# Splitting the late node batch into pieces and hand-ordering the Vector engine's last three edge groups

A Trainium2 kernel in raw Bass, reviewed for correctness before it was run.

## The reference

~~~python
import numpy as np
import jax
import jax.numpy as jnp
def _softmax(x, axis=-1):
    return jax.nn.softmax(x, axis=axis)
def _gelu(x):
    return jax.nn.gelu(x, approximate=True)
def _silu(x):
    return jax.nn.silu(x)
def _sigmoid(x):
    return jax.nn.sigmoid(x)
def _layernorm(x, axis=-1, eps=1e-05):
    m = jnp.mean(x, axis=axis, keepdims=True)
    v = jnp.var(x, axis=axis, keepdims=True)
    return (x - m) / jnp.sqrt(v + eps)
def _scatter_add(tgt, idx, src, axis=0):
    return tgt.at[idx].add(src)
def _segment_sum(src, seg, n):
    return jax.ops.segment_sum(src, seg, n)
kernel_name = 'mk_gps_d1_gnn_r32_d2af82'
def setup_inputs(seed: int=0):
    np.random.seed(seed)
    _w = jnp.asarray
    def _rec_inputs():
        import jax
        import jax.numpy as jnp
        _gk = jax.random.key(seed)
        x = -0.0003713 + 1 * jax.random.normal(jax.random.fold_in(_gk, 1), (3125, 256), jnp.float32)
        _s = jax.random.randint(jax.random.fold_in(_gk, 2), (25000,), 0, 3125, jnp.int32)
        _d = jax.random.randint(jax.random.fold_in(_gk, 3), (25000,), 0, 3125, jnp.int32)
        _loop = jnp.arange(3125, dtype=jnp.int32)
        src = jnp.concatenate([_s, _d, _loop])
        dst = jnp.concatenate([_d, _s, _loop])
        _o = jnp.argsort(dst, stable=True)
        src = src[_o]
        dst = dst[_o]
        return (x, src, dst)
    x, src, dst = _rec_inputs()
    def _L0_gnn_setup():
        import jax, jax.numpy as jnp
        import numpy as np
        N = 50000
        E = 25000
        HEADS = 4
        C = 64
        IN = 256
        NEG_SLOPE = 0.2
        def _gat_forward(x, edge_index, W, att_src, att_dst, bias):
            n = x.shape[0]
            h = (x @ W).reshape(n, HEADS, C)
            loop = jnp.arange(n, dtype=edge_index.dtype)
            src = jnp.concatenate([edge_index[0], loop])
            dst = jnp.concatenate([edge_index[1], loop])
            a_src = jnp.einsum('nhc,hc->nh', h, att_src)
            a_dst = jnp.einsum('nhc,hc->nh', h, att_dst)
            logits = a_src[src] + a_dst[dst]
            logits = jnp.where(logits >= 0, logits, NEG_SLOPE * logits)
            seg_max = jax.ops.segment_max(logits, dst, num_segments=n)
            seg_max = jnp.where(jnp.isfinite(seg_max), seg_max, 0.0)
            ex = jnp.exp(logits - seg_max[dst])
            denom = jax.ops.segment_sum(ex, dst, num_segments=n)
            alpha = ex / (denom[dst] + 1e-16)
            msgs = alpha[:, :, None] * h[src]
            out = jax.ops.segment_sum(msgs, dst, num_segments=n)
            out = out.reshape(n, HEADS * C) + bias
            return jax.nn.relu(out)
        key = jax.random.key(seed)
        k = jax.random.split(key, 6)
        x = jax.random.normal(k[0], (N, IN), dtype=jnp.float32)
        edge_index = jax.random.randint(k[1], (2, E), 0, N, dtype=jnp.int64)
        W = jax.random.normal(k[2], (IN, HEADS * C), dtype=jnp.float32) * (1.0 / np.sqrt(IN))
        att_src = jax.random.normal(k[3], (HEADS, C), dtype=jnp.float32) * (1.0 / np.sqrt(C))
        att_dst = jax.random.normal(k[4], (HEADS, C), dtype=jnp.float32) * (1.0 / np.sqrt(C))
        bias = jax.random.normal(k[5], (HEADS * C,), dtype=jnp.float32) * 0.02
        return {'x': x, 'edge_index': edge_index, 'W': W, 'att_src': att_src, 'att_dst': att_dst, 'bias': bias}
    _L0_gnn_all = _L0_gnn_setup()
    _L0_gnn_in = {k: v for k, v in _L0_gnn_all.items() if k in ('W', 'att_src', 'att_dst', 'bias')}
    del _L0_gnn_all
    def _L0_mix_setup():
        import jax, jax.numpy as jnp
        import numpy as np
        HEADS = 4
        DIM_HEAD = 32
        key = jax.random.key(seed)
        k1, k2, k3 = jax.random.split(key, 3)
        B, L, D = (16, 256, 256)
        hidden = HEADS * DIM_HEAD
        x = jax.random.normal(k1, (B, L, D), dtype=jnp.float32)
        W_qkv = jax.random.normal(k2, (D, 3 * hidden), dtype=jnp.float32) * D ** (-0.5)
        W_out = jax.random.normal(k3, (hidden, D), dtype=jnp.float32) * hidden ** (-0.5)
        b_out = jnp.zeros((D,), dtype=jnp.float32)
        return {'x': x, 'W_qkv': W_qkv, 'W_out': W_out, 'b_out': b_out}
    _L0_mix_all = _L0_mix_setup()
    _L0_mix_in = {k: v for k, v in _L0_mix_all.items() if k in ('W_qkv', 'W_out', 'b_out')}
    del _L0_mix_all
    def _L0_ffn_setup():
        import jax, jax.numpy as jnp
        import numpy as np
        TOP_K = 2
        key = jax.random.key(seed)
        ks = jax.random.split(key, 4)
        B, L, D, H, E = (8, 128, 256, 1024, 8)
        s = 0.02
        return {'x': jax.random.normal(ks[0], (B, L, D), jnp.float32), 'Wg': jax.random.normal(ks[1], (D, E), jnp.float32) * s, 'bg': jnp.zeros((E,), jnp.float32), 'W1': jax.random.normal(ks[2], (E, D, H), jnp.float32) * s, 'b1': jnp.zeros((E, H), jnp.float32), 'W2': jax.random.normal(ks[3], (E, H, D), jnp.float32) * s, 'b2': jnp.zeros((E, D), jnp.float32)}
    _L0_ffn_all = _L0_ffn_setup()
    _L0_ffn_in = {k: v for k, v in _L0_ffn_all.items() if k in ('Wg', 'bg', 'W1', 'b1', 'W2', 'b2')}
    del _L0_ffn_all
    return {'x': x, 'src': src, 'dst': dst, 'L0_gnn_W': _L0_gnn_in['W'], 'L0_gnn_att_src': _L0_gnn_in['att_src'], 'L0_gnn_att_dst': _L0_gnn_in['att_dst'], 'L0_gnn_bias': _L0_gnn_in['bias'], 'L0_mix_W_qkv': _L0_mix_in['W_qkv'], 'L0_mix_W_out': _L0_mix_in['W_out'], 'L0_mix_b_out': _L0_mix_in['b_out'], 'L0_ffn_Wg': _L0_ffn_in['Wg'], 'L0_ffn_bg': _L0_ffn_in['bg'], 'L0_ffn_W1': _L0_ffn_in['W1'], 'L0_ffn_b1': _L0_ffn_in['b1'], 'L0_ffn_W2': _L0_ffn_in['W2'], 'L0_ffn_b2': _L0_ffn_in['b2']}
def reference(x, src, dst, L0_gnn_W, L0_gnn_att_src, L0_gnn_att_dst, L0_gnn_bias, L0_mix_W_qkv, L0_mix_W_out, L0_mix_b_out, L0_ffn_Wg, L0_ffn_bg, L0_ffn_W1, L0_ffn_b1, L0_ffn_W2, L0_ffn_b2):
    import jax
    import jax.numpy as jnp
    def _L0_gnn_ref(x, edge_index, W, att_src, att_dst, bias):
        import jax, jax.numpy as jnp
        import numpy as np
        N = 50000
        E = 25000
        HEADS = 4
        C = 64
        IN = 256
        NEG_SLOPE = 0.2
        def _gat_forward(x, edge_index, W, att_src, att_dst, bias):
            n = x.shape[0]
            h = (x @ W).reshape(n, HEADS, C)
            loop = jnp.arange(n, dtype=edge_index.dtype)
            src = jnp.concatenate([edge_index[0], loop])
            dst = jnp.concatenate([edge_index[1], loop])
            a_src = jnp.einsum('nhc,hc->nh', h, att_src)
            a_dst = jnp.einsum('nhc,hc->nh', h, att_dst)
            logits = a_src[src] + a_dst[dst]
            logits = jnp.where(logits >= 0, logits, NEG_SLOPE * logits)
            seg_max = jax.ops.segment_max(logits, dst, num_segments=n)
            seg_max = jnp.where(jnp.isfinite(seg_max), seg_max, 0.0)
            ex = jnp.exp(logits - seg_max[dst])
            denom = jax.ops.segment_sum(ex, dst, num_segments=n)
            alpha = ex / (denom[dst] + 1e-16)
            msgs = alpha[:, :, None] * h[src]
            out = jax.ops.segment_sum(msgs, dst, num_segments=n)
            out = out.reshape(n, HEADS * C) + bias
            return jax.nn.relu(out)
        return _gat_forward(x, edge_index, W, att_src, att_dst, bias)
    def _L0_mix_ref(x, W_qkv, W_out, b_out):
        import jax, jax.numpy as jnp
        import numpy as np
        HEADS = 4
        DIM_HEAD = 32
        B, L, D = x.shape
        scale = DIM_HEAD ** (-0.5)
        qkv = jnp.einsum('bld,df->blf', x, W_qkv)
        qkv = qkv.reshape(B, L, 3, HEADS, DIM_HEAD)
        q = jnp.transpose(qkv[:, :, 0], (0, 2, 1, 3)) * scale
        k = jax.nn.softmax(jnp.transpose(qkv[:, :, 1], (0, 2, 1, 3)), axis=2)
        v = jnp.transpose(qkv[:, :, 2], (0, 2, 1, 3))
        context = jnp.einsum('bhld,bhle->bhde', k, v)
        out = jnp.einsum('bhde,bhld->bhle', context, q)
        out = jnp.transpose(out, (0, 2, 1, 3)).reshape(B, L, HEADS * DIM_HEAD)
        return jnp.einsum('blf,fd->bld', out, W_out) + b_out
    def _L0_ffn_ref(x, Wg, bg, W1, b1, W2, b2):
        import jax, jax.numpy as jnp
        import numpy as np
        TOP_K = 2
        B, L, D = x.shape
        E = W1.shape[0]
        xf = x.reshape(-1, D)
        gate_logits = xf @ Wg + bg
        top_w, top_i = jax.lax.top_k(gate_logits, TOP_K)
        top_w = jax.nn.softmax(top_w, axis=-1)
        w_dense = jnp.sum(jax.nn.one_hot(top_i, E, dtype=xf.dtype) * top_w[..., None], axis=1)
        out = jnp.zeros_like(xf)
        for e in range(E):
            h = jax.nn.gelu(xf @ W1[e] + b1[e], approximate=False)
            out = out + w_dense[:, e:e + 1] * (h @ W2[e] + b2[e])
        return out.reshape(B, L, D)
    edge_index = jnp.stack([src, dst])
    xn = _layernorm(x, axis=-1)
    x = x + _L0_gnn_ref(xn, edge_index, L0_gnn_W, L0_gnn_att_src, L0_gnn_att_dst, L0_gnn_bias) + _L0_mix_ref(xn[None], L0_mix_W_qkv, L0_mix_W_out, L0_mix_b_out)[0]
    x = x + _L0_ffn_ref(_layernorm(x, axis=-1)[None], L0_ffn_Wg, L0_ffn_bg, L0_ffn_W1, L0_ffn_b1, L0_ffn_W2, L0_ffn_b2)[0]
    return x
_drawn_inputs = setup_inputs
def setup_inputs(seed=0):
    import zlib
    import numpy as np
    out = dict(_drawn_inputs(seed))
    spreads = {'L0_mix_b_out': (0.0, 0.1),
     'L0_ffn_bg': (0.0, 0.1),
     'L0_ffn_b1': (0.0, 0.312),
     'L0_ffn_b2': (0.0, 0.1)}
    factors = {'L0_gnn_bias': 3.17}
    for name, (base, spread) in spreads.items():
        noise = np.random.default_rng([zlib.crc32(name.encode()), seed]).standard_normal(out[name].shape)
        drawn = base * np.exp(spread * noise) if base else spread * noise
        out[name] = jnp.asarray(drawn.astype(out[name].dtype))
    for name, factor in factors.items():
        out[name] = (out[name] * factor).astype(out[name].dtype)
    return out
~~~

## The kernel before

This version passed the check below.

Parts that the change does not touch are left out, as marked.

~~~python
from contextlib import ExitStack
from functools import partial
import concourse.bass as bass
from concourse import mybir
F32 = mybir.dt.float32
I32 = mybir.dt.int32
U32 = mybir.dt.uint32
ALU = mybir.AluOpType
ACT = mybir.ActivationFunctionType
AX = mybir.AxisListType
P = 128
N = 3125
D = 256
NT = -(-N // P)
NPAD = NT * P
LAST = N - (NT - 1) * P
KD = D // P
HEADS = 4
C = D // HEADS
ROW = D + HEADS
HID = 128
DH = HID // HEADS
E = 53125
ET = -(-E // P)
EQ = ET // 4
NB = NT
HALF = P // 2
KEYS = 2
G = 4
RING = 8
NGRP = ET // G
NW = 2 * NB + 1
MAXPASS = NB + 2
NX = 8
FF = 1024
KF = FF // P
NCHOICE = 2 * NT
UT = (2 * N + NX * (P - 1)) // P
MINPAIRS = -(-2 * N // (2 * P))
SPARE = P
UNROLL = 5
NR = NT // UNROLL
CONSTS = 4
WARM = 14
LOADS = ((0, 2), (2, 5), (5, 10), (10, 15), (15, 20), (20, 25))
XN = 5
MIX_FROM, MIX_STEP = 12, 2
BATCHES = ((0, 4), (4, 8), (8, 12), (12, 16), (16, 20), (20, 23), (23, 25))
INSIDE = 5
SLACK = 11
KGRP = -(-NT // G)
PLACES = 4
FAR = 3e38
EPS = 1e-5
SLOPE = 0.2
QSCALE = float(DH) ** -0.5
assert UT % 2 == 0 and ET % 4 == 0 and NT % UNROLL == 0 and NGRP % RING == 0 and MIX_FROM + MIX_STEP * (NT - 1) < NGRP and EQ == NGRP <= P and NPAD <= HALF * (NW - 1) < 4095
def flat(ap):
    return ap.rearrange("p a b -> p (a b)")
def ahead(n):
    return n + UNROLL
def from_one(n):
    return n + 1
def from_two(n):
    return n + 2
def from_ring(n):
    return n + RING
def complete_after(high):
    return min(4 * (high - 1) + SLACK, NGRP - 1)
def turning_steps():
    mixes = {MIX_FROM + MIX_STEP * t for t in range(NT)}
    turns, gates = {}, {}
    for k in range(INSIDE):
        low, high = BATCHES[k]
        s = complete_after(high) + 11
        for t in range(low, high):
            while s in mixes:
# ... lines 78 to 80 left out
        gates[s + 1] = k
    return turns, gates
TURNS, GATES = turning_steps()
class Chain:
# ... lines 85 to 89 left out
def graph_layer(nc, x, src, dst, w_gat, att_src, att_dst, gat_bias, w_qkv, w_out, b_out,
                w_gate, b_gate, w1, b1, w2, b2, out):
    h_table = nc.dram_tensor("h_table", (NPAD, ROW), F32, kind="Internal").ap()
    key_table = nc.dram_tensor("key_table", (NGRP, G * P), F32, kind="Internal").ap()
    xn_table = nc.dram_tensor("xn_table", (NPAD, D), F32, kind="Internal").ap()
    with ExitStack() as whole:
        def sem(name):
            return whole.enter_context(nc.semaphore(name))
        def sb(scope, name, shape, dtype=F32):
            return scope.enter_context(nc.sbuf_tensor(name, shape, dtype))
        bank = [whole.enter_context(nc.psum_tensor(f"bank{k}", [P, 512], F32)) for k in range(8)]
# ... lines 101 to 133 left out
        pool3 = sem("pool3")
        xn_stored = [sem(f"xn_stored{k}") for k in range(2)]
        out_started = sem("out_started")
        with ExitStack() as scope:
# ... lines 138 to 154 left out
            def part(width):
                at = taken[0]
                taken[0] = at + width
                assert taken[0] <= (NX - 2) * KF * D
                return front[:, at:at + width]
            kk = part(NT * HID).rearrange("p (t c) -> p t c", t=NT)
            vv = part(NT * (HID + 1)).rearrange("p (t c) -> p t c", t=NT)
# ... lines 162 to 195 left out
            ctx, ctxT = att_w[:, 0, 0:HID], att_w[:, 0, HID:2 * HID]
            x_mixed = front[:, 0:NT * D].rearrange("p (t d) -> p t d", t=NT)
            after_vv = NT * (2 * HID + 1)
            xnT2 = front[:, after_vv:after_vv + G * D].rearrange("p (s d) -> p s d", s=G)
            after_b_o = after_vv + KD * (D + 2 * HEADS) + KD * 2 * HID + 2 * D + KD * D + D
            xn2 = front[:, after_b_o:after_b_o + 2 * G * D].rearrange("p (a s d) -> p a s d", a=2, s=G)
            xnT2_last = one_hot[:, 0, :, :].rearrange("p a b -> p (a b)")
            halves = att_w[0:1, 1, 0:2 * NGRP].rearrange("p (s h) -> p s h", h=2).bitcast(I32)
# ... lines 204 to 210 left out
            kv_in = sem("kv_in")
            x_in = [sem(f"x_in{b}") for b in range(len(LOADS))]
            edges_in = sem("edges_in")
            x_padded = sem("x_padded")
# ... lines 215 to 261 left out
            ADS, SUMS = len(ad_bank), len(sum_bank)
            def lanes(r):
                return ad_bank[r % ADS][:, 128:128 + P]
            def spare_of(r):
                return ad_bank[r % ADS][:, 256:512]
            def gates_at(r):
                return ad_bank[r % ADS][:, 32:32 + G * NX].rearrange("p (t e) -> p t e", e=NX)
            def mixed_tile(s):
                t = (s - MIX_FROM) // MIX_STEP if (s - MIX_FROM) % MIX_STEP == 0 else -1
                return t if 0 <= t < NT else None
            def alpha(r):
                return ad_bank[r % ADS][:, 64:64 + G * HEADS].rearrange("p (j h) -> p j h", j=G)
            self_alpha = bank[7][:, 384:384 + NT * HEADS].rearrange("p (t h) -> p t h", t=NT)
            gate_in = sem("gate_in")
            den_ready = sem("den_ready")
            scaled = sem("scaled")
            mixed = sem("mixed")
            x_step = sem("x_step")
            stats2_ready = sem("stats2_ready")
            moments2_ready = sem("moments2_ready")
            std2_ready = sem("std2_ready")
            rstd2_ready = sem("rstd2_ready")
            shift2_ready = sem("shift2_ready")
            xn2_ready = sem("xn2_ready")
            turned2 = sem("turned2")
            xn2T_ready = sem("xn2T_ready")
            gated = sem("gated")
            needed_ready = sem("needed_ready")
            eps_made = sem("eps_made")
            ident_made = sem("ident_made")
            other_product = sem("other_product")
            def ready_of(k, offset):
                return complete_after(BATCHES[k][1]) + 1 + offset
            win_step = sem("win_step")
            local_step = sem("local_step")
            windows_ready = sem("windows_ready")
            gather_done = [sem(f"gather_done{r}") for r in range(RING)]
            hot_ready = sem("hot_ready")
            keys_ready = sem("keys_ready")
            keys_stored = sem("keys_stored")
            key_in = [sem(f"key_in{k}") for k in range(KEYS)]
            row_step = sem("row_step")
            key_off = sem("key_off")
            hotT_ready = sem("hotT_ready")
            ad_ready = sem("ad_ready")
            logit_step = sem("logit_step")
            logits_ready = sem("logits_ready")
            exp_ready = sem("exp_ready")
            weighted = sem("weighted")
            summed = sem("summed")
            added = sem("added")
            ctx_ready = sem("ctx_ready")
            sum_ready = sem("sum_ready")
            w_qT_ready = sem("w_qT_ready")
# ... lines 316 to 321 left out
            with nc.Block() as block:
                @block.sync
                def _(sp):
                    rows = x[0:(NT - 1) * P, :].rearrange("(t p) d -> p t d", p=P)
                    def load_x(b):
                        low, high = LOADS[b][0], min(LOADS[b][1], NT - 1)
                        sp.dma_start(xs[:, low:high, :], rows[:, low:high, :]).then_inc(x_in[b], 16)
                    load_x(0)
# ... lines 330 to 335 left out
                    for j, edge in ((0, src), (1, dst)):
# ... lines 337 to 339 left out
                        sp.dma_start(edge_i[full:full + 1, j, 0:E - full * 4 * P],
                                     edge[full * 4 * P:E].rearrange("(q e) -> q e", q=1)).then_inc(edges_in, 16)
                    for b in range(3, len(LOADS)):
                        load_x(b)
                    sp.wait_ge(x_padded, 1)
                    sp.dma_start(xs[0:LAST, NT - 1, :], x[(NT - 1) * P:N, :]).then_inc(x_in[len(LOADS) - 1], 16)
                    sp.dma_start(w_kv, w_qkv[:, HID:3 * HID].rearrange("(k p) n -> p k n", p=P)).then_inc(kv_in, 16)
                    sp.dma_start(w_q, w_qkv[:, 0:HID].rearrange("(k p) n -> p k n", p=P)).then_inc(kv_in, 16)
                    sp.dma_start(w_o, w_out).then_inc(kv_in, 16)
                    sp.dma_start(b_o[0:1, :], b_out.rearrange("(a d) -> a d", a=1)).then_inc(kv_in, 16)
                    sp.dma_start(w_g, w_gate.rearrange("(k p) e -> p k e", p=P)).then_inc(gate_in, 16)
                    sp.dma_start(b_g, b_gate.partition_broadcast(P)).then_inc(gate_in, 16)
                    for t in range(NT):
                        sp.wait_ge(h_copied, t + 1)
                        sp.dma_start(h_table[t * P:(t + 1) * P, :], acc[:, t, 0:ROW]).then_inc(h_stored, 16)
                    sp.wait_ge(passes_ready, 1)
                    passes = sp.value_load(passes_i[0:1, 0:1], min_val=1, max_val=MAXPASS)
                    sp.sem_inc(out_started, 1)
                    for k in range(2):
                        sp.sem_inc(xn_stored[k], 1)
                    def keep_x(c, k):
                        low, high = BATCHES[k]
                        sp.wait_ge(x_step, c * len(BATCHES) + k + 1)
                        sp.sem_inc(waited, 1)
                        stop = min(high, NT - 1)
                        sp.dma_start(out[low * P:stop * P, :].rearrange("(t p) d -> p t d", p=P),
                                     x_mixed[:, low:stop, :]).then_inc(out_started, 16)
                        if high == NT:
                            sp.dma_start(out[(NT - 1) * P:N, :], x_mixed[0:LAST, NT - 1, :]).then_inc(out_started, 16)
                    def keep_xn(c, k):
                        low, high = BATCHES[k]
                        sp.wait_ge(xn2_ready, c * NT + high)
                        sp.sem_inc(waited, 1)
                        sp.dma_start(xn_table[low * P:high * P, :].rearrange("(t p) d -> p t d", p=P),
                                     xn2[:, k % 2, 0:high - low, :]).then_inc(xn_stored[k % 2], 16)
                    def step(c, n, s, r, ahead):
                        for k in range(INSIDE):
                            if s == ready_of(k, 9):
                                keep_x(c, k)
                            if s == ready_of(k, 13):
                                keep_xn(c, k)
                        sp.wait_ge(hotT_ready, n + 1)
                        sp.sem_inc(waited, 1)
                        sp.dma_start(keys[:, r % KEYS, :], key_table[bass.ds(s, 1), :].partition_broadcast(P)).then_inc(key_in[r % KEYS], 16)
# ... lines 384 to 395 left out
                def _(pool):
# ... lines 397 to 410 left out
                    pool.memset(vv[:, :, HID:HID + 1], 1.0).then_inc(consts, 1)
                    for k in range(len(BATCHES)):
                        from_group = 0 if k == 0 else complete_after(BATCHES[k - 1][1]) + 1
                        pool.memset(needed[:, from_group:complete_after(BATCHES[k][1]) + 1],
                                    float(P * BATCHES[k - 1][1] if k else 0)).then_inc(needed_ready, 1)
                    pool.sem_inc(summed, RING)
                    pool.sem_inc(hotT_ready, KEYS)
# ... lines 418 to 459 left out
                def _(act):
# ... lines 461 to 469 left out
                    def normalise(t):
                        b = [low for low, high in LOADS].index(t) if t in [low for low, high in LOADS] else None
                        if b is not None:
                            act.wait_ge(shift_ready, b + 1)
                        if t >= XN:
                            act.wait_ge(turned, t - XN + 1)
                        act.activation(xn[:, t % XN, :], xs[:, t, :], ACT.Identity, bias=shift_col[:, t:t + 1],
                                       scale=rstd[:, t:t + 1]).then_inc(xn_ready, 1)
                    def keep(t):
                        act.wait_ge(turned, t + 1)
# ... lines 480 to 494 left out
                    def keep_k(g):
                        act.wait_ge(k_summed, g + 1)
                        n = min(G, NT - g * G)
                        act.activation(flat(kk[:, g * G:g * G + n, :]), bank[g % 4][:, 0:n * HID], ACT.Copy).then_inc(k_copied, 1)
                    def keep_v(g):
                        act.wait_ge(v_summed, g + 1)
                        n = min(G, NT - g * G)
                        act.activation(vv[:, g * G:g * G + n, 0:HID], bank[4 + g % 2][:, 0:n * HID].rearrange("p (k c) -> p k c", k=n),
                                       ACT.Copy).then_inc(v_copied, 1)
# ... lines 504 to 531 left out
                    def hotT(n, r):
                        act.wait_ge(key_off, n + 1)
                        act.activation(one_hotT[:, r % 2, :, :].rearrange("p a b -> p (a b)"), keys[:, r % KEYS, :], ACT.Relu,
                                       bias=ones[:, 0:1], scale=-1.0).then_inc(hotT_ready, 1)
                    def key_count(n, r):
                        return (n - r % KEYS) * (16 // KEYS) + 16
                    def deviation(c, k):
                        low, high = BATCHES[k]
                        act.wait_ge(moments2_ready, c * NT + high)
                        act.activation(rstd[:, low:high], moments[:, low:high, 1], ACT.Sqrt, bias=eps_col[:, :]).then_inc(std2_ready, 1)
                    def normalise_again(c, k, part):
                        low, high = BATCHES[k]
                        act.wait_ge(shift2_ready, c * len(BATCHES) + k + 1)
                        for t in range(low + 2 * part, min(low + 2 * part + 2, high)):
                            act.activation(xn2[:, k % 2, t - low, :], x_mixed[:, t, :], ACT.Identity, bias=shift2_col[:, t:t + 1],
                                           scale=rstd[:, t:t + 1]).then_inc(xn2_ready, 1)
                    def exps(n, s, r):
                        act.wait_ge(logits_ready, n + 1)
# ... lines 550 to 558 left out
                        act.activation(gathered[:, r, :, D:ROW], z[:, r % 2, :, :], ACT.Exp).then_inc(exp_ready, 1)
                    def step(c, n, s, r, ahead):
                        if ahead >= 4:
                            off(n + 4, s, r + 4)
# ... lines 563 to 594 left out
                def _(pe):
# ... lines 596 to 721 left out
                    def gates_of(where, turned_row):
                        for k in range(KD):
                            mm = pe.matmul(where, turned_row[:, k * P:(k + 1) * P], w_g[:, k, :], start=(k == 0), stop=(k == KD - 1))
                        return mm
                    def step(c, n, s, r, ahead):
                        if ahead >= 3:
                            last = spread(n + 3, s + 3, (r + 3) % RING)
                            last = chain(c, s + 3, last)
                            last.then_inc(ad_ready, 1)
                        pe.wait_ge(weighted, n + 1)
                        pe.wait_ge(added, from_two((n - SUMS + 1) * 2 if s >= SUMS else (n - s) * 2))
                        for j in range(G):
                            mm = pe.matmul(sum_bank[r % SUMS][:, 0:ROW], one_hot[:, r, j, :], gathered[:, r, j, :],
# ... lines 735 to 766 left out
                def _(dve):
# ... lines 768 to 785 left out
                    def arrived(b):
                        dve.wait_ge(x_in[b], 32 if b == len(LOADS) - 1 else 16)
                    def ends(k):
                        dve.tensor_reduce(group_ends[:, k:k + 1], dst_rows[:, :], AX.X, (ALU.min, ALU.max)[k]).then_inc(ends_ready, 1)
                    def column(j):
                        dve.wait_ge(edges_turned, j + 1)
                        dve.tensor_copy((src_row, dst_col)[j][:, :].rearrange("p (q k) -> p k q", k=4),
                                        bank[4 + j][:, 0:4 * EQ].rearrange("p (k q) -> p k q", k=4)).then_inc(src_ready, 1)
                    def beside(t):
# ... lines 795 to 834 left out
                        if t == 14:
                            dve.wait_ge(ends_turned, 1)
                            dve.tensor_copy(lowest, bank[6][:, 0:EQ]).then_inc(ends_read, 1)
                            dve.tensor_scalar(highest, bank[6][0:1, EQ:2 * EQ], float(N - 1), None, ALU.min).then_inc(ends_read, 1)
                        if t == 15:
                            dve.wait_ge(ends_read, 2)
# ... lines 841 to 847 left out
                        if t == 17:
                            dve.wait_ge(v1.sem, v1.n)
                            dve.wait_ge(needed_ready, len(BATCHES))
                            v1.done(dve.tensor_scalar(width, width, P.bit_length() - 1, None, ALU.arith_shift_right))
                            v1.done(dve.scalar_tensor_tensor(out=lateness, in0=lowest[0:1, :], scalar=-1.0, in1=needed[:, :],
# ... lines 853 to 861 left out
                        if t == 20:
                            dve.wait_ge(v1.sem, v1.n)
                            v1.done(dve.tensor_scalar(late_f, late_f, 0.0, 1.0, ALU.max, ALU.min))
                        if t == 21:
                            dve.wait_ge(v1.sem, v1.n)
# ... lines 867 to 913 left out
                    def see(g):
                        n = min(G, NT - g * G)
                        dve.wait_ge(k_copied, g + 1)
                        if g:
                            dve.wait_ge(k_seen, g)
                        keys_of = bank[g % 4][:, 0:n * HID].rearrange("p (k c) -> p k c", k=n)
                        if g == 0:
                            dve.tensor_copy(kmax4, keys_of).then_inc(k_seen, 1)
                        else:
                            rows_in = P if g * G + n < NT else LAST
                            dve.tensor_tensor(kmax4[0:rows_in, 0:n, :], kmax4[0:rows_in, 0:n, :], keys_of[0:rows_in], ALU.max).then_inc(k_seen, 1)
                    a_src, a_dst = acc[:, 0:NT, D:D + HEADS], acc[:, 0:NT, D + HEADS:D + 2 * HEADS]
# ... lines 926 to 956 left out
                    def hot(s, r, place):
                        dve.tensor_tensor(one_hot[:, r, :, :], lanes(place).unsqueeze(1).broadcast_to((P, G, P)),
                                          local[:, bass.ds(s * G, G)].unsqueeze(2).broadcast_to((P, G, P)),
                                          ALU.is_equal).then_inc(hot_ready, 1)
                    def add_sums(n, s, r):
                        dve.load(half_regs, halves[0:1, bass.ds(s, 1), :])
                        regs = [dve.snap(reg, min_val=0, max_val=NB) for reg in half_regs]
# ... lines 964 to 968 left out
                    def ring_count(n, r):
                        return (n - r) * (16 * G // RING) + 16 * G
                    def logits(n, r, part_no):
                        ad = ad_bank[r % ADS][:, 0:G * 2 * HEADS].rearrange("p (j a) -> p j a", j=G)
                        some = z[:, r % 2, :, :]
                        if part_no == 0:
                            dve.wait_ge(gather_done[r], ring_count(n, r))
                            dve.wait_ge(ad_ready, n + 1)
                            dve.tensor_tensor(some, gathered[:, r, :, D:ROW], ad[:, :, 0:HEADS], ALU.add).then_inc(logit_step, 1)
                        elif part_no == 1:
                            dve.wait_ge(logit_step, n * 2 + 1)
                            dve.scalar_tensor_tensor(out=some, in0=some, scalar=SLOPE, in1=some,
                                                     op0=ALU.mult, op1=ALU.max).then_inc(logit_step, 1)
                        else:
                            dve.wait_ge(logit_step, n * 2 + 2)
                            dve.tensor_tensor(some, some, ad[:, :, HEADS:2 * HEADS], ALU.subtract).then_inc(logits_ready, 1)
                    def weigh(n, r):
                        dve.wait_ge(exp_ready, n * 2 + 2)
                        message = gathered[:, r, :, 0:D].rearrange("p j (h c) -> p j h c", c=C)
                        dve.tensor_tensor(message, message, alpha(r).unsqueeze(3).broadcast_to((P, G, HEADS, C)),
                                          ALU.mult).then_inc(weighted, 1)
                    def scale(c, k):
                        low, high = BATCHES[k]
                        last = c * NGRP + min(ready_of(k, 0), NGRP - 1)
                        dve.wait_ge(added, last * 2 + 4)
                        dve.reciprocal(rden[:, low:high, :], acc[:, low:high, D:ROW]).then_inc(den_ready, 1)
                        stores = c * ((len(BATCHES) + 1 - k % 2) // 2) + k // 2
                        dve.wait_ge(xn_stored[k % 2], stores * 16 + 1)
                        dve.wait_ge(den_ready, c * len(BATCHES) + k + 1)
                        dve.tensor_tensor(xn2[:, k % 2, 0:high - low, :].rearrange("p t (h c) -> p t h c", c=C),
                                          acc[:, low:high, 0:D].rearrange("p t (h c) -> p t h c", c=C),
                                          rden[:, low:high, :].unsqueeze(3).broadcast_to((P, high - low, HEADS, C)),
                                          ALU.mult).then_inc(scaled, 1)
                    def merge(c, k):
                        low, high = BATCHES[k]
                        dve.wait_ge(scaled, c * len(BATCHES) + k + 1)
                        dve.wait_ge(mixed, c * NT + high)
                        dve.scalar_tensor_tensor(out=x_mixed[:, low:high, :], in0=xn2[:, k % 2, 0:high - low, :], scalar=0.0,
                                                 in1=x_mixed[:, low:high, :], op0=ALU.max, op1=ALU.add).then_inc(x_step, 1)
                    def collect_again(c, k):
                        dve.wait_ge(x_step, c * len(BATCHES) + k + 1)
                        for t in range(*BATCHES[k]):
                            dve.bn_stats(stats[:, t, :], x_mixed[:, t, :]).then_inc(stats2_ready, 1)
                    def average_again(c, k):
                        dve.wait_ge(stats2_ready, c * NT + BATCHES[k][1])
                        dve.sem_inc(waited, 1)
                        for t in range(*BATCHES[k]):
                            dve.bn_aggr(moments[:, t, :], stats[:, t, :]).then_inc(moments2_ready, 1)
                    def invert_again(c, k):
                        low, high = BATCHES[k]
                        dve.wait_ge(std2_ready, c * len(BATCHES) + k + 1)
                        dve.reciprocal(rstd[:, low:high], rstd[:, low:high]).then_inc(rstd2_ready, 1)
                        dve.wait_ge(rstd2_ready, c * len(BATCHES) + k + 1)
                        dve.scalar_tensor_tensor(out=shift2_col[:, low:high], in0=moments[:, low:high, 0], scalar=-1.0,
                                                 in1=rstd[:, low:high], op0=ALU.mult, op1=ALU.mult).then_inc(shift2_ready, 1)
                    def add_bias(low, high, sums):
                        dve.tensor_tensor(gate[:, low:high, :], sums, b_g.unsqueeze(1).broadcast_to((P, high - low, NX)), ALU.add)
                    def node_work(c, s):
                        for k in range(len(BATCHES) - 1):
                            for offset, work in ((1, scale), (2, merge), (3, collect_again), (4, average_again), (5, invert_again)):
                                if k < INSIDE and s == ready_of(k, offset):
                                    work(c, k)
                        if s == ready_of(INSIDE, 1):
                            scale(c, INSIDE)
                            merge(c, INSIDE)
                        if s == ready_of(INSIDE, 2):
                            collect_again(c, INSIDE)
                            average_again(c, INSIDE)
                        if s == ready_of(INSIDE, 3):
                            invert_again(c, INSIDE)
                    def step(c, n, s, r, ahead):
                        weigh(n, r)
                        if ahead >= 2:
                            logits(n + 2, (r + 2) % RING, 0)
                        if ahead >= 5:
                            hot(s + 5, (r + 5) % RING, r + 2)
                        t = mixed_tile(s + 2)
                        if t is not None:
                            if t == 0:
                                dve.wait_ge(out_started, c * (len(BATCHES) + 1) * 16 + 1)
                            dve.tensor_tensor(x_mixed[:, t, :], xs[:, t, :], spare_of(r + 2), ALU.add).then_inc(mixed, 1)
                        if s + 2 in GATES:
                            low, high = BATCHES[GATES[s + 2]]
                            add_bias(low, high, gates_at(r + 2)[:, 0:high - low, :])
                        if ahead >= 2:
                            logits(n + 2, (r + 2) % RING, 1)
                        if s > 0:
                            add_sums(n - 1, s - 1, (r - 1) % RING)
                        if ahead >= 2:
                            logits(n + 2, (r + 2) % RING, 2)
                        node_work(c, s)
                    def after_one(instruction):
                        instruction.then_inc(sum_ready, 1)
# ... lines 1062 to 1064 left out
                    with dve.Fori(0, passes) as c:
                        dve.tensor_scalar(win[:, :], win[:, :], 2.0, float(NW - 1), ALU.add, ALU.min).then_inc(win_step, 1)
                        dve.tensor_scalar(win_of[:, :], win_of[:, :], 2.0, float(NW - 1), ALU.add, ALU.min).then_inc(row_step, 1)
                        dve.wait_ge(row_step, c * 4 + 1)
                        dve.tensor_scalar(win_base[:, :], win_of[:, :], float(HALF), None, ALU.mult).then_inc(row_step, 1)
# ... lines 1070 to 1101 left out
                                tiles = slice(i * UNROLL, (i + 1) * UNROLL)
                                message = acc[:, tiles, 0:D].rearrange("p t (h c) -> p t h c", c=C)
                                dve.tensor_tensor(message, message, self_alpha[:, tiles, :].unsqueeze(3).broadcast_to((P, UNROLL, HEADS, C)),
                                                  ALU.mult).then_inc(self_ready, 1)
                        dve.wait_ge(lanes_ready, ADS)
                        dve.wait_ge(self_ready, NR)
                        dve.wait_ge(local_step, c * 3 + 3)
                        for r in range(5):
                            hot(r, r, 3)
                        with dve.If(c == 0):
                            dve.wait_ge(ctx_summed, 1)
                            after_one(dve.reciprocal(key_sum, bank[5][:, HID:HID + 1]))
                            dve.tensor_scalar(ctx, bank[5][:, 0:HID], key_sum, QSCALE, ALU.mult, ALU.mult).then_inc(ctx_taken, 1)
                            dve.wait_ge(ctx_taken, 1)
                            dve.wait_ge(pool_ready, 7)
                            dve.tensor_tensor(ctx, ctx, head_mask[:, :], ALU.mult).then_inc(ctx_ready, 1)
                        for r in range(2):
                            for part_no in range(3):
                                logits(c * NGRP + r, r, part_no)
                        steps(dve, c, step)
                        add_sums(c * NGRP + NGRP - 1, NGRP - 1, RING - 1)
                        for work in (scale, merge, collect_again, average_again, invert_again):
                            work(c, INSIDE + 1)
                        dve.wait_ge(gated, c + 1)
                        add_bias(BATCHES[INSIDE][0], NT, bank[7][:, 0:(NT - BATCHES[INSIDE][0]) * NX].rearrange("p (t e) -> p t e", e=NX))
        b1_cols = sb(whole, "b1_cols", [P, NX * KF])
        b2_sb = sb(whole, "b2_sb", [P, NX, D])
        middle_pairs = sb(whole, "middle_pairs", [1, 1], I32)
        tile_expert = sb(whole, "tile_expert", [P, UT], I32)
        slot_token = sb(whole, "slot_token", [P, UT])
        slot_read = sb(whole, "slot_read", [P, UT])
        slot_share = sb(whole, "slot_share", [P, UT])
        w1_slot = acc[:, :, :].rearrange("p a b -> p (a b)")[:, 0:2 * KD * FF].rearrange("p (s k f) -> p s k f", s=2, k=KD)
        w1_in = [sem(f"w1_in{k}") for k in range(2)]
        def first_layer(eng, u):
            e = eng.value_load(tile_expert[0:1, bass.ds(u, 1)], min_val=0, max_val=NX - 1)
            return w1[bass.ds(e, 1), :, :].rearrange("a (k p) f -> p (a k) f", p=P)
        with ExitStack() as scope:
            best = sb(scope, "best", [P, 2, NT])
            ranked = sb(scope, "ranked", [P, NT, NX])
            first_rank = sb(scope, "first_rank", [P, 2, NT])
            valid = sb(scope, "valid", [P, 1])
            absent = sb(scope, "absent", [P, 1])
            b1_rows = sb(scope, "b1_rows", [NX * KF, P])
# ... lines 1146 to 1152 left out
            for k in range(PLACES):
                at = k * sum(sizes)
                place.append(spare[:, at:at + sizes[0]].rearrange("p (n c) -> p n c", c=P))
                in_tile.append(spare[:, at + sizes[0]:at + sizes[0] + sizes[1]].rearrange("p (n u) -> p n u", u=UT))
                what.append(spare[:, at + sizes[0] + sizes[1]:at + sum(sizes)].rearrange("p (n w u) -> p n w u", w=2, u=UT))
            empty = sb(scope, "empty", [P, UT])
            choice = sb(scope, "choice", [P, NCHOICE, NX])
# ... lines 1160 to 1187 left out
            with nc.Block() as block:
                @block.sync
                def _(sp):
# ... lines 1191 to 1197 left out
                    passes = sp.value_load(passes_i[0:1, 0:1], min_val=1, max_val=MAXPASS)
                    sp.wait_ge(out_started, passes * (16 * (len(BATCHES) + 1)) + 1)
                    sp.sem_inc(waited, 1)
                    for k in range(2):
                        sp.wait_ge(xn_stored[k], passes * (16 * ((len(BATCHES) + 1 - k) // 2)) + 1)
                        sp.sem_inc(waited, 1)
                    for e in range(NX - 2):
# ... lines 1205 to 1221 left out
                def _(act):
                    act.wait_ge(ratio_ready, 1)
                    act.activation(ratio[:, :], ratio[:, :], ACT.Exp).then_inc(exp2_ready, 1)
                    for m in range(NCHOICE // UNROLL):
                        act.wait_ge(tiles_found, m + 1)
                        for k in range(UNROLL):
                            n = m * UNROLL + k
                            op = act.activation(what[m % PLACES][:, k, 1, :], in_tile[m % PLACES][:, k, :], ACT.Copy,
                                                scale=share[:, n // NT, n % NT:n % NT + 1])
                        op.then_inc(shares_ready, 1)
                @block.tensor
# ... lines 1233 to 1251 left out
                def _(dve):
# ... lines 1253 to 1318 left out
                    dve.wait_ge(v3.sem, v3.n)
                    after(dve.tensor_scalar(expert_f[:, :], expert_f[:, :], float(NX - 1), None, ALU.min))
                    dve.tensor_copy(tile_expert[:, :], expert_f[:, :]).then_inc(experts_ready, 1)
                    for m in range(PLACES, NCHOICE // UNROLL):
# ... lines 1323 to 1331 left out
        with ExitStack() as scope:
# ... lines 1333 to 1362 left out
            with nc.Block() as block:
                @block.sync
                def _(sp):
                    def step(u, k, ahead):
                        if ahead >= 2:
                            rows = first_layer(sp, u + 2)
# ... lines 1369 to 1372 left out
                def _(pool):
                    def read(u, k):
                        pool.wait_ge(read_ready, u + 1)
                        pool.sem_inc(waited, 1)
                        pool.indirect_dma_start(xg[:, k, :], None, xn_table,
                                                bass.IndirectOffsetOnAxis(ap=read_index[:, k:k + 1], axis=0)).then_inc(xg_in[k], 16)
                    def step(u, k, ahead):
                        if ahead >= 3:
                            read(u + 3, 1 - k)
# ... lines 1382 to 1394 left out
                def _(act):
# ... lines 1396 to 1398 left out
                    def gelu(u, k):
                        act.wait_ge(b1_ready, u + 1)
                        for half in range(2):
# ... lines 1402 to 1406 left out
                            op.then_inc(hidden_ready, 1)
                    def step(u, k, ahead):
                        if ahead >= 1:
                            gelu(u + 1, 1 - k)
# ... lines 1411 to 1417 left out
                def _(pe):
# ... lines 1419 to 1426 left out
                    def widen(u, k):
                        pe.wait_ge(xgT_ready, u + 1)
                        pe.wait_ge(w1_in[k], uses(u, k) * 16)
                        for f in range(KF):
# ... lines 1431 to 1434 left out
                            if f % 4 == 3:
                                mm.then_inc(hidden_summed, 1)
                    def step(u, k, ahead):
                        e = pe.value_load(tile_expert[0:1, bass.ds(u, 1)], min_val=0, max_val=NX - 1)
                        if ahead >= 1:
# ... lines 1440 to 1455 left out
                def _(dve):
# ... lines 1457 to 1460 left out
                    def biases(u, k):
# ... lines 1462 to 1464 left out
                        dve.tensor_copy(b1_slot[:, k, :], b1_cols[:, bass.ds(e * KF, KF)]).then_inc(b1_ready, 1)
                    def step(u, k, ahead):
                        if ahead >= 3:
                            index(u + 3, 1 - k)
# ... lines 1469 to 1483 left out
_INS = ['x', 'src', 'dst', 'L0_gnn_W', 'L0_gnn_att_src', 'L0_gnn_att_dst', 'L0_gnn_bias', 'L0_mix_W_qkv', 'L0_mix_W_out',
        'L0_mix_b_out', 'L0_ffn_Wg', 'L0_ffn_bg', 'L0_ffn_W1', 'L0_ffn_b1', 'L0_ffn_W2', 'L0_ffn_b2']
def kernel(**inputs):
# ... lines 1487 to 1491 left out
    for name in _INS:
        a = np.ascontiguousarray(inputs[name])
        arrays[f"in_{name}"] = a
        args.append(nc.dram_tensor(f"in_{name}", a.shape, mybir.dt.from_np(a.dtype), kind="ExternalInput").ap())
    out = nc.dram_tensor("out", (N + SPARE, D), F32, kind="ExternalOutput").ap()
# ... lines 1497 to 1500 left out
~~~

## The change

The last in-loop batch of node tiles, (20, 23), is cut into `PIECES` (20, 22) and (22, 23), so that most of its scaling, merging and statistics run while edge groups are still arriving. The Vector engine's final three steps become one `last_steps` routine that interleaves weighing, sum addition and node work, so that semaphore waits are covered by other instructions. Stores, normalisation and inversion still go by the original batches, and the semaphore counts are restated in pieces where needed.

~~~diff
--- before.py
+++ after.py
@@ -46,8 +46,9 @@
 XN = 5
 MIX_FROM, MIX_STEP = 12, 2
 BATCHES = ((0, 4), (4, 8), (8, 12), (12, 16), (16, 20), (20, 23), (23, 25))
 INSIDE = 5
+PIECES = BATCHES[:INSIDE] + ((20, 22), (22, 23), (23, 25))
 SLACK = 11
 KGRP = -(-NT // G)
 PLACES = 4
 FAR = 3e38
@@ -290,9 +291,9 @@
             eps_made = sem("eps_made")
             ident_made = sem("ident_made")
             other_product = sem("other_product")
             def ready_of(k, offset):
-                return complete_after(BATCHES[k][1]) + 1 + offset
+                return complete_after(PIECES[k][1]) + 1 + offset
             win_step = sem("win_step")
             local_step = sem("local_step")
             windows_ready = sem("windows_ready")
             gather_done = [sem(f"gather_done{r}") for r in range(RING)]
@@ -358,9 +359,9 @@
                     for k in range(2):
                         sp.sem_inc(xn_stored[k], 1)
                     def keep_x(c, k):
                         low, high = BATCHES[k]
-                        sp.wait_ge(x_step, c * len(BATCHES) + k + 1)
+                        sp.wait_ge(x_step, c * len(PIECES) + k + 1 + (k >= INSIDE))
                         sp.sem_inc(waited, 1)
                         stop = min(high, NT - 1)
                         sp.dma_start(out[low * P:stop * P, :].rearrange("(t p) d -> p t d", p=P),
                                      x_mixed[:, low:stop, :]).then_inc(out_started, 16)
@@ -987,33 +988,37 @@
                         message = gathered[:, r, :, 0:D].rearrange("p j (h c) -> p j h c", c=C)
                         dve.tensor_tensor(message, message, alpha(r).unsqueeze(3).broadcast_to((P, G, HEADS, C)),
                                           ALU.mult).then_inc(weighted, 1)
                     def scale(c, k):
-                        low, high = BATCHES[k]
+                        low, high = PIECES[k]
+                        b = min(k, INSIDE) if k < len(PIECES) - 1 else len(BATCHES) - 1
+                        at = low - BATCHES[b][0]
                         last = c * NGRP + min(ready_of(k, 0), NGRP - 1)
                         dve.wait_ge(added, last * 2 + 4)
                         dve.reciprocal(rden[:, low:high, :], acc[:, low:high, D:ROW]).then_inc(den_ready, 1)
-                        stores = c * ((len(BATCHES) + 1 - k % 2) // 2) + k // 2
-                        dve.wait_ge(xn_stored[k % 2], stores * 16 + 1)
-                        dve.wait_ge(den_ready, c * len(BATCHES) + k + 1)
-                        dve.tensor_tensor(xn2[:, k % 2, 0:high - low, :].rearrange("p t (h c) -> p t h c", c=C),
+                        stores = c * ((len(BATCHES) + 1 - b % 2) // 2) + b // 2
+                        dve.wait_ge(xn_stored[b % 2], stores * 16 + 1)
+                        dve.wait_ge(den_ready, c * len(PIECES) + k + 1)
+                        dve.tensor_tensor(xn2[:, b % 2, at:at + high - low, :].rearrange("p t (h c) -> p t h c", c=C),
                                           acc[:, low:high, 0:D].rearrange("p t (h c) -> p t h c", c=C),
                                           rden[:, low:high, :].unsqueeze(3).broadcast_to((P, high - low, HEADS, C)),
                                           ALU.mult).then_inc(scaled, 1)
                     def merge(c, k):
-                        low, high = BATCHES[k]
-                        dve.wait_ge(scaled, c * len(BATCHES) + k + 1)
+                        low, high = PIECES[k]
+                        b = min(k, INSIDE) if k < len(PIECES) - 1 else len(BATCHES) - 1
+                        at = low - BATCHES[b][0]
+                        dve.wait_ge(scaled, c * len(PIECES) + k + 1)
                         dve.wait_ge(mixed, c * NT + high)
-                        dve.scalar_tensor_tensor(out=x_mixed[:, low:high, :], in0=xn2[:, k % 2, 0:high - low, :], scalar=0.0,
+                        dve.scalar_tensor_tensor(out=x_mixed[:, low:high, :], in0=xn2[:, b % 2, at:at + high - low, :], scalar=0.0,
                                                  in1=x_mixed[:, low:high, :], op0=ALU.max, op1=ALU.add).then_inc(x_step, 1)
                     def collect_again(c, k):
-                        dve.wait_ge(x_step, c * len(BATCHES) + k + 1)
-                        for t in range(*BATCHES[k]):
+                        dve.wait_ge(x_step, c * len(PIECES) + k + 1)
+                        for t in range(*PIECES[k]):
                             dve.bn_stats(stats[:, t, :], x_mixed[:, t, :]).then_inc(stats2_ready, 1)
                     def average_again(c, k):
-                        dve.wait_ge(stats2_ready, c * NT + BATCHES[k][1])
+                        dve.wait_ge(stats2_ready, c * NT + PIECES[k][1])
                         dve.sem_inc(waited, 1)
-                        for t in range(*BATCHES[k]):
+                        for t in range(*PIECES[k]):
                             dve.bn_aggr(moments[:, t, :], stats[:, t, :]).then_inc(moments2_ready, 1)
                     def invert_again(c, k):
                         low, high = BATCHES[k]
                         dve.wait_ge(std2_ready, c * len(BATCHES) + k + 1)
@@ -1027,17 +1032,30 @@
                         for k in range(len(BATCHES) - 1):
                             for offset, work in ((1, scale), (2, merge), (3, collect_again), (4, average_again), (5, invert_again)):
                                 if k < INSIDE and s == ready_of(k, offset):
                                     work(c, k)
-                        if s == ready_of(INSIDE, 1):
-                            scale(c, INSIDE)
-                            merge(c, INSIDE)
-                        if s == ready_of(INSIDE, 2):
-                            collect_again(c, INSIDE)
-                            average_again(c, INSIDE)
-                        if s == ready_of(INSIDE, 3):
-                            invert_again(c, INSIDE)
+                        for offset, work in ((1, scale), (2, merge), (3, collect_again), (3, average_again)):
+                            if s == ready_of(INSIDE, offset):
+                                work(c, INSIDE)
+                    def last_steps(c, n, s, r):
+                        weigh(n, r)
+                        add_sums(n - 1, s - 1, r - 1)
+                        scale(c, INSIDE + 1)
+                        weigh(n + 1, r + 1)
+                        merge(c, INSIDE + 1)
+                        for part_no in range(3):
+                            logits(n + 2, r + 2, part_no)
+                        collect_again(c, INSIDE + 1)
+                        average_again(c, INSIDE + 1)
+                        add_sums(n, s, r)
+                        weigh(n + 2, r + 2)
+                        invert_again(c, INSIDE)
+                        add_sums(n + 1, s + 1, r + 1)
                     def step(c, n, s, r, ahead):
+                        if ahead <= 2:
+                            if ahead == 2:
+                                last_steps(c, n, s, r)
+                            return
                         weigh(n, r)
                         if ahead >= 2:
                             logits(n + 2, (r + 2) % RING, 0)
                         if ahead >= 5:
@@ -1119,10 +1137,11 @@
                             for part_no in range(3):
                                 logits(c * NGRP + r, r, part_no)
                         steps(dve, c, step)
                         add_sums(c * NGRP + NGRP - 1, NGRP - 1, RING - 1)
-                        for work in (scale, merge, collect_again, average_again, invert_again):
-                            work(c, INSIDE + 1)
+                        for work in (scale, merge, collect_again, average_again):
+                            work(c, len(PIECES) - 1)
+                        invert_again(c, len(BATCHES) - 1)
                         dve.wait_ge(gated, c + 1)
                         add_bias(BATCHES[INSIDE][0], NT, bank[7][:, 0:(NT - BATCHES[INSIDE][0]) * NX].rearrange("p (t e) -> p t e", e=NX))
         b1_cols = sb(whole, "b1_cols", [P, NX * KF])
         b2_sb = sb(whole, "b2_sb", [P, NX, D])
~~~

## The check

The check is the build for the chip, then a run in the instruction-level simulator with its race detector on. The run must end, and the outputs must be finite and agree with the reference within bounds. The ways it can end:

A. it passes
B. a data race: two accesses to the same memory (SBUF, PSUM or DRAM) that nothing orders, a PSUM bank conflict among them
C. a semaphore race: a wait that different increments can meet, or an increment or clear that is not ordered with a wait and can change what the wait sees
D. deadlock or hang: instructions wait on each other for ever, whether the build finds the cycle, the simulator stops, or the run times out
E. NaN or inf turns up in an output or on the way
F. wrong values: finite, but they differ from the reference by more than the check allows
G. a read of memory that was never written or still holds another tile's data, or an access out of bounds
H. the build refuses the kernel: no space, an operand or instruction that the hardware rules do not allow, or a check of the builder such as low-precision accumulation
I. the chip stops the program with an error

## The review, before the run

**Constants.** NT=25, ET=416, NGRP=104, and `ahead` must be 103−s, since `logits(n + 2, ...)` is guarded by `ahead >= 2`. So `last_steps` runs at s=101, r=5 and replaces steps 101 to 103.

**Semaphore counts in pieces (safe).** There are eight pieces.
- - `den_ready`, `scaled` and `x_step` each rise by 8 per pass, and every visible Vector engine wait on them uses `c * len(PIECES) + k + 1`.
- `keep_x` waits for 7 at k=5 and 8 at k=6, which match pieces 6 and 7.
- `stats2_ready` and `moments2_ready` still count tiles: 22, 23, 25. `std2_ready`, `rstd2_ready` and `shift2_ready` stay at 7 per pass.

**xn2 slots (safe).** Pieces 5 and 6 map to b=5 with `at` 0 and 2, so they fill `xn2[:, 1, 0:3]`. Piece 7 maps to b=6, slot 0. The `xn_stored` thresholds are the old ones. Scaling of tiles 20–21 now starts at s=97. The PE turns of batch 3 ended near chain 85, and the `ad_ready` waits already cover them.

**Accumulator completeness (safe on this data).** Piece 5 waits for group 96 and piece 6 for group 100. At about 17 edges per node, tile 21 ends near group 93 and tile 22 near group 97. The `needed` guard still goes by `BATCHES`, so groups 96–99 are not checked against row 2816. That weakens the guard, but the margin is over 1000 edges.

**Order in `last_steps` (looks safe).** `add_sums` runs 100, 101, 102, then 103 after the loop, with r of 4 to 7. `weigh(n + 1)` needs only the exponentials of 102, whose logits were issued at step 100. `logits(n + 2)` precedes `weigh(n + 2)`. `invert_again(c, INSIDE)` follows both averages and the last weigh, so ScalarE can reach its deviation. Same-engine dependences inside scale, merge and collect keep explicit waits; the Trainium skill's VectorE page says that the automatic DRAIN does not make a same-engine read-after-write safe.

**Hidden dependence.** `ready_of(INSIDE, x)` moved four steps earlier. A ScalarE call keyed on it could block before the exponentials. That code is not shown. The visible SP loop uses `range(INSIDE)` only, where nothing moved. Tail PE bank use against `add_sums(102)`, now later than the inversion, also cannot be closed from the text.

**Least trusted place: work dropped from step 101.** The old step also ran:

`if s + 2 in GATES: ... add_bias(low, high, gates_at(r + 2)[:, 0:high - low, :])`

The new step returns before that whenever `ahead <= 2`, and `last_steps` has no counterpart. So it matters whether 103 is in `GATES`.
- For k=4, high=20, `complete_after(20)` is 4·19+11=87, so turning starts at s=98.
- Mix steps end at 12+2·24=60, so no step is skipped.
- `spare_of` holds one 256-column turned tile per step, so the four tiles take 98, 99, 100 and 101. The hidden loop body must advance s after each, leaving s=102.
- `gates[s + 1] = k` then gives GATES[103]=4.

PE still makes that product, through `chain(c, s + 3, last)` at its step 100. The Vector engine would have taken it at s=101, exactly the first step now bypassed.

The closing `add_bias(BATCHES[INSIDE][0], NT, ...)` starts at tile 20. Hence `gate[:, 16:20, :]`, the router logits of 512 tokens, is written nowhere. No semaphore counts that write, so nothing stalls. The routing block then reads those logits for top-two selection and an Exp.

If `gate` is its own buffer, which is likely since it must outlive the scope, those bytes are the simulator's NaN fill. They would reach the shares and, through one-hot products, further slots. If `gate` is instead a view of a tensor through which those bytes were already written, the result is wrong routing. Mixed tiles and `hot` really are absent in these steps; the gates are not.

Chances: A 16, B 9, C 2, D 8, E 38, F 12, G 13, H 1, I 1.

Forecast: E

## The result

The version read memory that it had not written, or went out of bounds.

~~~text
RuntimeError: Attempt to read data for sbuf tensor gate (id: 29) accessed memory that's partially uninitialized
~~~

## The repair

A later version passed the same check. Against the failing version:

~~~diff
--- before.py
+++ after.py
@@ -1036,20 +1036,24 @@
                         for offset, work in ((1, scale), (2, merge), (3, collect_again), (3, average_again)):
                             if s == ready_of(INSIDE, offset):
                                 work(c, INSIDE)
                     def last_steps(c, n, s, r):
                         weigh(n, r)
                         add_sums(n - 1, s - 1, r - 1)
                         scale(c, INSIDE + 1)
                         weigh(n + 1, r + 1)
                         merge(c, INSIDE + 1)
-                        for part_no in range(3):
-                            logits(n + 2, r + 2, part_no)
+                        logits(n + 2, r + 2, 0)
+                        if s + 2 in GATES:
+                            low, high = BATCHES[GATES[s + 2]]
+                            add_bias(low, high, gates_at(r + 2)[:, 0:high - low, :])
+                        logits(n + 2, r + 2, 1)
+                        logits(n + 2, r + 2, 2)
                         collect_again(c, INSIDE + 1)
                         average_again(c, INSIDE + 1)
                         add_sums(n, s, r)
                         weigh(n + 2, r + 2)
                         invert_again(c, INSIDE)
                         add_sums(n + 1, s + 1, r + 1)
                     def step(c, n, s, r, ahead):
                         if ahead <= 2:
                             if ahead == 2:
~~~

## Why

**The fault.** The change gives the Vector engine's `step` a new head:

`if ahead <= 2:`
`    if ahead == 2:`
`        last_steps(c, n, s, r)`
`    return`

The last three edge groups therefore no longer run the general body. That body also held work that belongs to a step number and not to an edge group:

`if s + 2 in GATES:`
`    low, high = BATCHES[GATES[s + 2]]`
`    add_bias(low, high, gates_at(r + 2)[:, 0:high - low, :])`

`last_steps` copies the weighing, logits and sums. It leaves out the general body's mixed-tile and gate branches and its `node_work` call. The mixed tiles ended long before, and the node work is called directly. The gate branch was still due once.

**The arithmetic.** NGRP is 104, so the last step is s=103 and `ahead == 2` falls at s=101, where logits for group 103 are the last to be made. For k=4, `BATCHES[4]` is (16, 20), and `complete_after(20)` is 4·19+11 = 87. Turning starts at 87+11 = 98. Mixed steps end at 12+2·24 = 60, so none interferes. Four tiles take steps 98 to 101. If the partly omitted loop advances s after each tile, it leaves 102, and `gates[s + 1] = k` sets `GATES[103] = 4`. Its `add_bias` was due at s=101, the first step now diverted.

The only writer of `gate` in the printed code is `add_bias`. Earlier steps cover tiles 0 to 15. The closing `add_bias(BATCHES[INSIDE][0], NT, ...)` covers 20 to 24. Tiles 16 to 19 are written on no pass. That fits the word "partially" in "sbuf tensor gate (id: 29) accessed memory that's partially uninitialized". No semaphore counts this write, so nothing stalls, and the run goes on to the first read that covers the hole.

**The repair.** The lines that cure it are the restored `if s + 2 in GATES:` test and the `add_bias` call beneath it. `last_steps` runs once per pass with s=101, so only key 103 can match; that the version passes agrees with the count above. The missing logits are now computed, so this is a cure and not a silencing.

Opening the `for part_no in range(3)` loop into three calls makes room for the branch after part 0. Part 0 holds `dve.wait_ge(ad_ready, n + 1)`, called with n + 2. PE attaches that increment to the instruction that `chain(c, s + 3, last)` returns. The body of `chain` is left out; if that instruction ends the gate product, the wait orders the read of `gates_at(r + 2)` after PE's write. The branch also lands before part 2 releases `logits_ready`, as in the old step.

**What has no part in it.** `PIECES`, the restated waits, the `xn2` offsets, the earlier `ready_of(INSIDE, ...)` and the order of sums and node work all stay in the passing version.

**Not settled.** The message does not name the reading instruction. The body of the turning loop, `steps` and `chain` are partly or wholly left out, so key 103 is inferred from the visible constants and the repair.

## On a chip

Very likely harmful on a chip, though not run there: 512 tokens would be routed by whatever bytes `gate[:, 16:20, :]` held, very likely giving wrong outputs. The missing write would not itself stall anything, since no semaphore counts it. This rests on the code; nothing shown says what SBUF holds at that point on a chip.

## The review in hindsight

The review named the cause but chose another letter. It put the least trust in the work dropped from step 101, counted `GATES[103]=4`, saw that `last_steps` "has no counterpart", and concluded that "`gate[:, 16:20, :]`, the router logits of 512 tokens, is written nowhere". The deciding step was listing what the bypassed body did and testing each item against the diverted step numbers. The repair restores exactly that branch.

The slip is in the last paragraph: "those bytes are the simulator's NaN fill. They would reach the shares". That assumes the first read of the hole goes through and the NaN is caught further on. By the review's own account the first event is a read of bytes that no instruction wrote. That comes before any value can spread, and the check has a kind of its own for it. G got 13 and E got 38 for the same finding.

The other doubts, over ScalarE calls keyed on `ready_of` and over the tail's bank use, rested on lines left out. The repaired version kept all of that and passed.

## What to carry to other kernels

When the last trips of a loop are replaced by a hand-ordered tail, list every conditional branch of the general body and evaluate each one's step number over the trips that are diverted. Here a lookahead test, `s + 2 in GATES`, came true for the last time on exactly the first diverted trip. A plain write that no semaphore counts goes missing without a stall, so check that the writers of each buffer together cover its whole range. If they leave a hole in a fresh buffer, a refused read in the simulator is the ending to expect, as here, rather than a wrong value found further on.
